# PSUM staging of the edge-sum and transpose tiles in the two-layer GNN kernel, and the PE/ACT handshakes around them

A Trainium2 kernel in raw Bass, reviewed for correctness before it was run.

## The reference

~~~python
import numpy as np
import jax
import jax.numpy as jnp
def _softmax(x, axis=-1):
    return jax.nn.softmax(x, axis=axis)
def _gelu(x):
    return jax.nn.gelu(x, approximate=True)
def _silu(x):
    return jax.nn.silu(x)
def _sigmoid(x):
    return jax.nn.sigmoid(x)
def _layernorm(x, axis=-1, eps=1e-05):
    m = jnp.mean(x, axis=axis, keepdims=True)
    v = jnp.var(x, axis=axis, keepdims=True)
    return (x - m) / jnp.sqrt(v + eps)
def _scatter_add(tgt, idx, src, axis=0):
    return tgt.at[idx].add(src)
def _segment_sum(src, seg, n):
    return jax.ops.segment_sum(src, seg, n)
kernel_name = 'mk_gnn_preln_d2_gnn_r64_58d3a8'
def setup_inputs(seed: int=0):
    np.random.seed(seed)
    _w = jnp.asarray
    def _rec_inputs():
        import jax
        import jax.numpy as jnp
        _gk = jax.random.key(seed)
        x = -0.0005121 + 1.001 * jax.random.normal(jax.random.fold_in(_gk, 1), (100000, 32), jnp.float32)
        src = jax.random.randint(jax.random.fold_in(_gk, 2), (50000,), 0, 100000, jnp.int32)
        dst = jnp.minimum((100000 * jax.random.uniform(jax.random.fold_in(_gk, 3), (50000,)) ** 2.0).astype(jnp.int32), 99999)
        _o = jnp.argsort(dst, stable=True)
        src = src[_o]
        dst = dst[_o]
        edge_attr_3 = 0.000549083 + 1.00031 * jax.random.normal(jax.random.fold_in(_gk, 12), (50000, 3), jnp.float32)
        edge_attr_32 = -9.77346e-05 + 0.999888 * jax.random.normal(jax.random.fold_in(_gk, 13), (50000, 32), jnp.float32)
        edge_attr_5 = -0.000325185 + 1.00005 * jax.random.normal(jax.random.fold_in(_gk, 14), (50000, 5), jnp.float32)
        edge_weight1 = 0.000452788 + 0.999756 * jax.random.normal(jax.random.fold_in(_gk, 16), (50000, 1), jnp.float32)
        return (x, src, dst, edge_attr_3, edge_attr_32, edge_attr_5, edge_weight1)
    x, src, dst, edge_attr_3, edge_attr_32, edge_attr_5, edge_weight1 = _rec_inputs()
    def _L0_gnn_setup():
        import jax, jax.numpy as jnp
        import numpy as np
        import math
        M = 8
        COMBOS = [(0, 0, 0), (0, 1, 1), (1, 0, 1), (1, 1, 0), (1, 1, 1), (2, 1, 1)]
        def _cg_coeff(j1, m1, j2, m2, j3, m3):
            if m3 != m1 + m2:
                return 0.0
            f = math.factorial
            vmin = max(0, j2 - j3 - m1, j1 + m2 - j3)
            vmax = min(j1 + j2 - j3, j1 - m1, j2 + m2)
            pref = (2 * j3 + 1) * f(j3 + j1 - j2) * f(j3 - j1 + j2) * f(j1 + j2 - j3) / f(j1 + j2 + j3 + 1)
            pref *= f(j3 + m3) * f(j3 - m3) * f(j1 - m1) * f(j1 + m1) * f(j2 - m2) * f(j2 + m2)
            s = 0.0
            for v in range(vmin, vmax + 1):
                s += (-1) ** v / (f(v) * f(j1 + j2 - j3 - v) * f(j1 - m1 - v) * f(j2 + m2 - v) * f(j3 - j2 + m1 + v) * f(j3 - j1 - m2 + v))
            return math.sqrt(pref) * s
        def _su2_cg(l1, l2, l3):
            C = np.zeros((2 * l1 + 1, 2 * l2 + 1, 2 * l3 + 1), dtype=np.complex128)
            for m1 in range(-l1, l1 + 1):
                for m2 in range(-l2, l2 + 1):
                    m3 = m1 + m2
                    if -l3 <= m3 <= l3:
                        C[m1 + l1, m2 + l2, m3 + l3] = _cg_coeff(l1, m1, l2, m2, l3, m3)
            return C
        def _qmat(l):
            q = np.zeros((2 * l + 1, 2 * l + 1), dtype=np.complex128)
            for m in range(-l, 0):
                q[l + m, l + abs(m)] = 1 / np.sqrt(2)
                q[l + m, l - abs(m)] = -1j / np.sqrt(2)
            q[l, l] = 1.0
            for m in range(1, l + 1):
                q[l + m, l + abs(m)] = (-1) ** m / np.sqrt(2)
                q[l + m, l - abs(m)] = 1j * (-1) ** m / np.sqrt(2)
            return (-1j) ** l * q
        def _so3_cg(l1, l2, l3):
            C = np.einsum('ij,kl,mn,ikn->jlm', _qmat(l1), _qmat(l2), np.conj(_qmat(l3)).T, _su2_cg(l1, l2, l3))
            assert np.abs(C.imag).max() < 1e-06
            C = C.real
            return C / np.linalg.norm(C)
        CG = {c: jnp.asarray(_so3_cg(*c), dtype=jnp.float32) for c in COMBOS}
        N, E = (100000, 25000)
        ks = jax.random.split(jax.random.key(seed), 6)
        return {'node_irreps': jax.random.normal(ks[0], (N, 4 * M), jnp.float32), 'edge_index': jax.random.randint(ks[1], (2, E), 0, N, dtype=jnp.int32), 'sh0': jax.random.normal(ks[2], (E, 1), jnp.float32), 'sh1': jax.random.normal(ks[3], (E, 3), jnp.float32), 'sh2': jax.random.normal(ks[4], (E, 5), jnp.float32), 'W': jax.random.normal(ks[5], (len(COMBOS), M, M), jnp.float32)}
    _L0_gnn_all = _L0_gnn_setup()
    _L0_gnn_in = {k: v for k, v in _L0_gnn_all.items() if k in ('W',)}
    del _L0_gnn_all
    def _L1_gnn_setup():
        import jax, jax.numpy as jnp
        import numpy as np
        N_NODES = 50000
        N_EDGES = 25000
        D_FEAT = 32
        key = jax.random.key(seed)
        k1, k2, k3, k4 = jax.random.split(key, 4)
        node_feat = jax.random.normal(k1, (N_NODES, D_FEAT), dtype=jnp.float32)
        edge_feat = jax.random.normal(k2, (N_EDGES, D_FEAT), dtype=jnp.float32)
        eps = jnp.zeros((1,), dtype=jnp.float32)
        src = jax.random.randint(k3, (N_EDGES,), 0, N_NODES, dtype=jnp.int64)
        dst = jax.random.randint(k4, (N_EDGES,), 0, N_NODES, dtype=jnp.int64)
        return {'node_feat': node_feat, 'edge_feat': edge_feat, 'eps': eps, 'src': src, 'dst': dst}
    _L1_gnn_all = _L1_gnn_setup()
    _L1_gnn_in = {k: v for k, v in _L1_gnn_all.items() if k in ('eps',)}
    del _L1_gnn_all
    return {'x': x, 'src': src, 'dst': dst, 'edge_attr_3': edge_attr_3, 'edge_attr_32': edge_attr_32, 'edge_attr_5': edge_attr_5, 'edge_weight1': edge_weight1, 'L0_gnn_W': _L0_gnn_in['W'], 'L1_gnn_eps': _L1_gnn_in['eps']}
def reference(x, src, dst, edge_attr_3, edge_attr_32, edge_attr_5, edge_weight1, L0_gnn_W, L1_gnn_eps):
    import jax
    import jax.numpy as jnp
    def _L0_gnn_ref(node_irreps, edge_index, sh0, sh1, sh2, W):
        import jax, jax.numpy as jnp
        import numpy as np
        import math
        M = 8
        COMBOS = [(0, 0, 0), (0, 1, 1), (1, 0, 1), (1, 1, 0), (1, 1, 1), (2, 1, 1)]
        def _cg_coeff(j1, m1, j2, m2, j3, m3):
            if m3 != m1 + m2:
                return 0.0
            f = math.factorial
            vmin = max(0, j2 - j3 - m1, j1 + m2 - j3)
            vmax = min(j1 + j2 - j3, j1 - m1, j2 + m2)
            pref = (2 * j3 + 1) * f(j3 + j1 - j2) * f(j3 - j1 + j2) * f(j1 + j2 - j3) / f(j1 + j2 + j3 + 1)
            pref *= f(j3 + m3) * f(j3 - m3) * f(j1 - m1) * f(j1 + m1) * f(j2 - m2) * f(j2 + m2)
            s = 0.0
            for v in range(vmin, vmax + 1):
                s += (-1) ** v / (f(v) * f(j1 + j2 - j3 - v) * f(j1 - m1 - v) * f(j2 + m2 - v) * f(j3 - j2 + m1 + v) * f(j3 - j1 - m2 + v))
            return math.sqrt(pref) * s
        def _su2_cg(l1, l2, l3):
            C = np.zeros((2 * l1 + 1, 2 * l2 + 1, 2 * l3 + 1), dtype=np.complex128)
            for m1 in range(-l1, l1 + 1):
                for m2 in range(-l2, l2 + 1):
                    m3 = m1 + m2
                    if -l3 <= m3 <= l3:
                        C[m1 + l1, m2 + l2, m3 + l3] = _cg_coeff(l1, m1, l2, m2, l3, m3)
            return C
        def _qmat(l):
            q = np.zeros((2 * l + 1, 2 * l + 1), dtype=np.complex128)
            for m in range(-l, 0):
                q[l + m, l + abs(m)] = 1 / np.sqrt(2)
                q[l + m, l - abs(m)] = -1j / np.sqrt(2)
            q[l, l] = 1.0
            for m in range(1, l + 1):
                q[l + m, l + abs(m)] = (-1) ** m / np.sqrt(2)
                q[l + m, l - abs(m)] = 1j * (-1) ** m / np.sqrt(2)
            return (-1j) ** l * q
        def _so3_cg(l1, l2, l3):
            C = np.einsum('ij,kl,mn,ikn->jlm', _qmat(l1), _qmat(l2), np.conj(_qmat(l3)).T, _su2_cg(l1, l2, l3))
            assert np.abs(C.imag).max() < 1e-06
            C = C.real
            return C / np.linalg.norm(C)
        CG = {c: jnp.asarray(_so3_cg(*c), dtype=jnp.float32) for c in COMBOS}
        N, E = (node_irreps.shape[0], edge_index.shape[1])
        src = node_irreps[edge_index[0]]
        feats = {0: src[:, :M][:, :, None], 1: src[:, M:].reshape(E, M, 3)}
        sh = {0: sh0, 1: sh1, 2: sh2}
        msg = {0: jnp.zeros((E, M, 1), node_irreps.dtype), 1: jnp.zeros((E, M, 3), node_irreps.dtype)}
        for idx, (le, ln, lo) in enumerate(COMBOS):
            base = jnp.einsum('ijk,ei,emj->emk', CG[le, ln, lo], sh[le], feats[ln])
            msg[lo] = msg[lo] + jnp.einsum('io,eik->eok', W[idx], base)
        tgt = edge_index[1]
        agg0 = jax.ops.segment_sum(msg[0].reshape(E, M), tgt, num_segments=N)
        agg1 = jax.ops.segment_sum(msg[1].reshape(E, 3 * M), tgt, num_segments=N)
        return jnp.concatenate([agg0, agg1], axis=1)
    def _L1_gnn_ref(node_feat, edge_feat, eps, src, dst):
        import jax, jax.numpy as jnp
        import numpy as np
        N_NODES = 50000
        N_EDGES = 25000
        D_FEAT = 32
        m = jax.nn.relu(node_feat[src] + edge_feat)
        neigh = jax.ops.segment_sum(m, dst, num_segments=node_feat.shape[0])
        return (1.0 + eps[0]) * node_feat + neigh
    edge_index = jnp.stack([src, dst])
    h = jnp.maximum(_layernorm(x, axis=-1), 0.0)
    x = x + _L0_gnn_ref(h, edge_index, edge_weight1, edge_attr_3, edge_attr_5, L0_gnn_W)
    h = jnp.maximum(_layernorm(x, axis=-1), 0.0)
    x = x + _L1_gnn_ref(h, edge_attr_32, L1_gnn_eps, src, dst)
    return x
_drawn_inputs = setup_inputs
def setup_inputs(seed=0):
    import zlib
    import numpy as np
    out = dict(_drawn_inputs(seed))
    spreads = {}
    factors = {}
    for name, (base, spread) in spreads.items():
        noise = np.random.default_rng([zlib.crc32(name.encode()), seed]).standard_normal(out[name].shape)
        drawn = base * np.exp(spread * noise) if base else spread * noise
        out[name] = jnp.asarray(drawn.astype(out[name].dtype))
    for name, factor in factors.items():
        out[name] = (out[name] * factor).astype(out[name].dtype)
    return out
~~~

## The kernel before

This version failed with a data race:

~~~text
PsumBankConflict: PSUM bank conflict (core 0): PE WRITE(total) and the earlier Activation READ(total) both use PSUM bank 7, partitions 0-31, and nothing orders them: the earlier instruction is Activation instruction #33 and engine PE is only synchronized with Activation instructions through #32. Two engines may not access one 2048-byte PSUM bank within the same 32-partition quadrant at the same time, reads included and whether or not their bytes overlap (here partitions 0-127 on Activation and 0-127 on PE): the bank is one single-ported RAM per partition and the hardware does not arbitrate. On trn2 the NEFF runs to completion and NRT reports TRAINIUM_NC_ERROR_TYPE_PSUM_COLLISION (NRT_EXEC_COMPLETED_WITH_ERR, code 1004), a colliding read can return corrupted data and a colliding Activation or DVE write is mostly dropped; measured for every pairing of a PE write, an Activation read or write and a DVE read or write in one block, clean across quadrants and across banks. Order the two with a semaphore wait, or put them on different banks. (neuron-cc's scheduler fences such pairs, in a pass concourse does not run; Tile serializes the accesses to each PSUM bank.)
Prior Instruction I-1413 : ACT Activation wait:S[l1_total_ready]>=13 out=[dt.float32@sum_ring_set+768:[[896, 128], [1, 64]]] in=[dt.float32@total_set:[[512, 128], [1, 64]], 0, 1, 0] func=ActivationFunctionType.Copy  update:S[l1_total_copied]++1
[cut]
~~~

~~~python
import math
from contextlib import ExitStack
import numpy as np
import concourse.bass as bass
import concourse.mybir as mybir
P = 128
NODES, FEAT, EDGES = 100000, 32, 50000
MULT = 8
SPH = 9
EPS_LN = 1e-5
PAIRS_PER_CHUNK = 7
CHUNK = 2 * PAIRS_PER_CHUNK
CHUNKS_PER_BODY = 2
BODY = CHUNK * CHUNKS_PER_BODY
BODY_PAIRS = BODY // 2
BODIES = -(-EDGES // (P * BODY))
TILES = BODIES * BODY
PAIRS = TILES // 2
SPARE = NODES
PAD_DST = NODES + 2 * P
DENSE_ROWS = 56
DENSE_STEPS = 2 * -(-(PAD_DST + 1) // (2 * P * DENSE_ROWS))
ROWS_PER_PART = DENSE_STEPS * DENSE_ROWS
TABLE = P * ROWS_PER_PART
AHEAD = {1: 2, 2: 6}
COMBOS = [(0, 0, 0), (0, 1, 1), (1, 0, 1), (1, 1, 0), (1, 1, 1), (2, 1, 1)]
def clebsch_gordan():
    f = math.factorial
    def coefficient(j1, m1, j2, m2, j3, m3):
        if m3 != m1 + m2:
            return 0.0
        low = max(0, j2 - j3 - m1, j1 + m2 - j3)
        high = min(j1 + j2 - j3, j1 - m1, j2 + m2)
        pref = (2 * j3 + 1) * f(j3 + j1 - j2) * f(j3 - j1 + j2) * f(j1 + j2 - j3) / f(j1 + j2 + j3 + 1)
        pref *= f(j3 + m3) * f(j3 - m3) * f(j1 - m1) * f(j1 + m1) * f(j2 - m2) * f(j2 + m2)
        s = 0.0
        for v in range(low, high + 1):
            s += (-1) ** v / (f(v) * f(j1 + j2 - j3 - v) * f(j1 - m1 - v) * f(j2 + m2 - v)
                              * f(j3 - j2 + m1 + v) * f(j3 - j1 - m2 + v))
        return math.sqrt(pref) * s
    def su2(l1, l2, l3):
        c = np.zeros((2 * l1 + 1, 2 * l2 + 1, 2 * l3 + 1), dtype=np.complex128)
        for m1 in range(-l1, l1 + 1):
            for m2 in range(-l2, l2 + 1):
                if -l3 <= m1 + m2 <= l3:
                    c[m1 + l1, m2 + l2, m1 + m2 + l3] = coefficient(l1, m1, l2, m2, l3, m1 + m2)
        return c
    def real_basis(l):
        q = np.zeros((2 * l + 1, 2 * l + 1), dtype=np.complex128)
        for m in range(-l, 0):
            q[l + m, l + abs(m)] = 1 / np.sqrt(2)
            q[l + m, l - abs(m)] = -1j / np.sqrt(2)
        q[l, l] = 1.0
        for m in range(1, l + 1):
            q[l + m, l + abs(m)] = (-1) ** m / np.sqrt(2)
            q[l + m, l - abs(m)] = 1j * (-1) ** m / np.sqrt(2)
        return (-1j) ** l * q
    out = {}
    for l1, l2, l3 in COMBOS:
        c = np.einsum("ij,kl,mn,ikn->jlm", real_basis(l1), real_basis(l2),
                      np.conj(real_basis(l3)).T, su2(l1, l2, l3)).real
        out[l1, l2, l3] = (c / np.linalg.norm(c)).astype(np.float32)
    return out
def channel(f):
    return (0, f, 0) if f < MULT else (1, (f - MULT) // 3, (f - MULT) % 3)
def cg_table():
    cg = clebsch_gordan()
    sph = [(0, 0)] + [(1, i) for i in range(3)] + [(2, i) for i in range(5)]
    table = np.zeros((FEAT, FEAT, SPH), np.float32)
    for fi in range(FEAT):
        ln, _, j = channel(fi)
        for fo in range(FEAT):
            lo, _, k = channel(fo)
            for s, (le, i) in enumerate(sph):
                if (le, ln, lo) in cg:
                    table[fi, fo, s] = cg[le, ln, lo][i, j, k]
    return table.reshape(FEAT, FEAT * SPH)
W_BLOCKS = [(0, 3), (1, 1), (2, 4), (5, 5)]
def build(nc, x, src, dst, sh, edge_feat, cg, w_rows, eps, x1, out):
    fp32, i32 = mybir.dt.float32, mybir.dt.int32
    ALU, ACT, AX = mybir.AluOpType, mybir.ActivationFunctionType, mybir.AxisListType
    OUTS = FEAT * SPH
    ds = bass.ds
    with ExitStack() as ctx:
        def sb(name, shape, dt=fp32):
            return ctx.enter_context(nc.sbuf_tensor(name, shape, dt))
        def ps(name, shape):
            return ctx.enter_context(nc.psum_tensor(name, shape, fp32))
        def sem(name):
            return ctx.enter_context(nc.semaphore(name))
        sh_all = sb("sh_all", [P, TILES * SPH])
        edge_all = sb("edge_all", [P, TILES * FEAT])
        dst_int = sb("dst_int", [P, TILES], i32)
        dst_all = sb("dst_all", [P, TILES])
        off_spare = sb("off_spare", [P, TILES])
        row_all = sb("row_all", [P, TILES], i32)
        fetched = sb("fetched", [P, TILES * FEAT])
        ident = sb("ident", [P, P])
        earlier = sb("earlier", [P, 3 * P])
        spare_int = sb("spare_int", [P, 2], i32)
        spare = sb("spare", [P, 2])
        cg_sb = sb("cg_sb", [2 * FEAT, OUTS])
        w_sb = sb("w_sb", [2 * FEAT, len(W_BLOCKS) * MULT])
        mix = sb("mix", [2 * FEAT, OUTS])
        ln_eps = sb("ln_eps", [P, 1])
        gin_scale = sb("gin_scale", [P, 1])
        src_ring = sb("src_ring", [P, BODY], i32)
        gather_ring = sb("gather_ring", [P, BODY, FEAT])
        dst_ring = sb("dst_ring", [P, BODY])
        row_ring = sb("row_ring", [P, BODY], i32)
        sum_ring = sb("sum_ring", [P, BODY, FEAT])
        h_ring = sb("h_ring", [P, BODY, FEAT])
        hT = sb("hT", [2 * FEAT, 2, P])
        same = sb("same", [P, 2, 2, 2 * P])
        msg = sb("msg", [P, 2, 2, FEAT])
        prod = sb("prod", [P, 2, FEAT, SPH])
        junk = sb("junk", [P, 3 * P])
        earlier_n = sb("earlier_n", [P, 2])
        shift = sb("shift", [P, 2])
        ln_sum = sb("ln_sum", [P, CHUNK])
        centred = sb("centred", [P, CHUNK, FEAT])
        square = sb("square", [P, CHUNK, FEAT])
        ln_var = sb("ln_var", [P, CHUNK])
        ln_std = sb("ln_std", [P, CHUNK])
        ln_rstd = sb("ln_rstd", [P, CHUNK])
        normed = sb("normed", [P, CHUNK, FEAT])
        D = DENSE_ROWS
        dx = sb("dx", [P, 2, D, FEAT])
        d_out = sb("d_out", [P, 2, D, FEAT])
        d_cen = sb("d_cen", [P, D, FEAT])
        d_sq = sb("d_sq", [P, D, FEAT])
        d_h = sb("d_h", [P, D, FEAT])
        d_sum = sb("d_sum", [P, D])
        d_var = sb("d_var", [P, D])
        d_std = sb("d_std", [P, D])
        d_rstd = sb("d_rstd", [P, D])
        dstT = [ps(f"dstT{i}", [P, 512]) for i in range(2)]
        hT_ps = ps("hT_ps", [P, 512])
        y = [ps(f"y{i}", [P, 2, 512]) for i in range(2)]
        total = ps("total", [P, 512])
        edges_in = sem("edges_in")
        feat_in = sem("feat_in")
        x1_copied = sem("x1_copied")
        masks_ready = sem("masks_ready")
        consts_step = sem("consts_step")
        consts_ready = sem("consts_ready")
        dst_ready = sem("dst_ready")
        names = ["added", "dstT_ready", "hT_ready", "hT_copied", "y_ready", "y_used", "same_ready",
                 "earlier_ready", "shift_ready", "msg_ready", "total_ready", "total_copied",
                 "ring_dst_ready", "summed", "centred_ready", "square_ready", "var_ready", "std_ready",
                 "rstd_ready", "normed_ready", "chunk_ready", "unrelued", "src0", "src1",
                 "gathered0", "gathered1", "fetched0", "fetched1", "rows_ready", "gather_begun", "add_begun"]
        S = {layer: {n: sem(f"l{layer}_{n}") for n in names} for layer in (1, 2)}
        dn = {n: sem("dense_" + n) for n in ["in0", "in1", "summed", "centred", "square", "var", "std",
                                              "rstd", "h", "out", "stored0", "stored1"]}
        block = ctx.enter_context(nc.Block())
        def wait(eng, s, value):
            if isinstance(value, int) and value <= 0:
                return
            eng.wait_ge(s, value)
        def add_landed(i, pair):
            if isinstance(i, int) and i * BODY_PAIRS + pair < 0:
                return 0
            return i * BODY_PAIRS + pair + 2
        def bodies(eng, body):
            body(0)
            with eng.Fori(1, BODIES) as i:
                body(i)
        def cols(i, k, n, width=1):
            return ds(i * (BODY * width) + k * width, n * width)
        @block.sync
        def _(sp):
            def fetch(layer):
                s = S[layer]
                src_sem = [s["src0"], s["src1"]]
                fetched_sem = [s["fetched0"], s["fetched1"]]
                gathered = [s["gathered0"], s["gathered1"]]
                sp.dma_start(src_ring[:, 0:CHUNK], src[:, 0:CHUNK]).then_inc(src_sem[0], 16)
                with sp.Fori(0, BODIES) as i:
                    for h in range(2):
                        nxt = 1 - h
                        sp.wait_ge(s["gather_begun"], i * 2 + h + 1)
                        sp.dma_start(src_ring[:, nxt * CHUNK:(nxt + 1) * CHUNK],
                                     src[:, cols(i, (h + 1) * CHUNK, CHUNK)]).then_inc(src_sem[nxt], 16)
                        sp.wait_ge(gathered[h], i * (16 * CHUNK) + 16 * CHUNK)
                        sp.dma_start(fetched[:, cols(i, h * CHUNK, CHUNK, FEAT)],
                                     gather_ring[:, h * CHUNK:(h + 1) * CHUNK, :].rearrange("p t f -> p (t f)"))\
                            .then_inc(fetched_sem[h], 16)
                sp.wait_ge(src_sem[0], 16 * (BODIES + 1))
            sp.dma_start(dst_int[:, :], dst).then_inc(edges_in, 16)
            sp.dma_start(cg_sb[0:FEAT, :], cg).then_inc(edges_in, 16)
            sp.dma_start(cg_sb[FEAT:2 * FEAT, :], cg).then_inc(edges_in, 16)
            sp.dma_start(w_sb[:, :], w_rows).then_inc(edges_in, 16)
            sp.dma_start(gin_scale[:, :], eps.to_broadcast([P, 1])).then_inc(edges_in, 16)
            sp.dma_start(sh_all[:, :], sh).then_inc(edges_in, 16)
            sp.dma_start(x1.rearrange("(a b) f -> a (b f)", a=1024),
                         x.rearrange("(a b) f -> a (b f)", a=1024)).then_inc(x1_copied, 16)
            fetch(1)
            sp.dma_start(edge_all[:, :], edge_feat).then_inc(feat_in, 16)
            fetch(2)
        @block.gpsimd
        def _(pool):
            def gather(layer, table, i, h, k):
                s = S[layer]
                t = h * CHUNK + k
                if k == 0:
                    pool.wait_ge(s[f"src{h}"], i * 16 + 16)
                    pool.wait_ge(s[f"fetched{h}"], i * 16)
                    pool.sem_inc(s["gather_begun"], 1)
                pool.indirect_dma_start(gather_ring[:, t, :], None, table,
                                        bass.IndirectOffsetOnAxis(src_ring[:, t:t + 1], 0))\
                    .then_inc(s[f"gathered{h}"], 16)
            def add(layer, table, i, pair):
                s = S[layer]
                pool.wait_ge(s["total_copied"], i * BODY_PAIRS + pair + 1)
                pool.wait_ge(s["added"], i * (32 * BODY_PAIRS) + 32 * pair)
                pool.sem_inc(s["add_begun"], 1)
                for t in (2 * pair, 2 * pair + 1):
                    pool.indirect_dma_start(table, bass.IndirectOffsetOnAxis(row_ring[:, t:t + 1], 0),
                                            sum_ring[:, t, :], None, compute_op=ALU.add)\
                        .then_inc(s["added"], 16)
            def layer_dmas(layer, source, target, wait_for_target):
                ahead = AHEAD[layer]
                with pool.Fori(0, ahead) as i:
                    for t in range(BODY):
                        gather(layer, source, i, t // CHUNK, t % CHUNK)
                wait_for_target()
                with pool.Fori(ahead, BODIES) as i:
                    for pair in range(BODY_PAIRS):
                        for t in (2 * pair, 2 * pair + 1):
                            gather(layer, source, i, t // CHUNK, t % CHUNK)
                        add(layer, target, i - ahead, pair)
                with pool.Fori(BODIES - ahead, BODIES) as i:
                    for pair in range(BODY_PAIRS):
                        add(layer, target, i, pair)
                pool.wait_ge(S[layer]["added"], 32 * PAIRS)
            nc.gpsimd.memset(ident[:, :], 0.0).then_inc(masks_ready, 1)
            nc.gpsimd.memset(earlier[:, :], 1.0).then_inc(masks_ready, 1)
            nc.gpsimd.iota(spare_int[:, :], pattern=[[P, 2]], base=SPARE, channel_multiplier=1)\
                .then_inc(masks_ready, 1)
            pool.wait_ge(masks_ready, 3)
            nc.gpsimd.affine_select(out=ident[:, :], in_=ident[:, :], compare_op=ALU.not_equal, fill=1.0,
                                    base=0, pattern=[[-1, P]], channel_multiplier=1).then_inc(masks_ready, 1)
            for at in (0, 2 * P):
                nc.gpsimd.affine_select(out=earlier[:, at:at + P], in_=earlier[:, at:at + P],
                                        compare_op=ALU.is_gt, fill=0.0, base=0, pattern=[[-1, P]],
                                        channel_multiplier=1).then_inc(masks_ready, 1)
            layer_dmas(1, x, x1, lambda: pool.wait_ge(x1_copied, 16))
            pool.wait_ge(S[1]["fetched0"], 16 * BODIES)
            pool.wait_ge(S[1]["fetched1"], 16 * BODIES)
            def dense_stored():
                pool.wait_ge(dn["stored0"], 16 * (DENSE_STEPS // 2))
                pool.wait_ge(dn["stored1"], 16 * (DENSE_STEPS // 2))
            layer_dmas(2, x1, out, dense_stored)
        @block.scalar
        def _(act):
            def ring_dst(layer, i, h):
                s = S[layer]
                wait(act, s["dstT_ready"], i * BODY_PAIRS + (h - 1) * PAIRS_PER_CHUNK)
                nc.scalar.activation(dst_ring[:, h * CHUNK:(h + 1) * CHUNK],
                                     dst_all[:, cols(i, h * CHUNK, CHUNK)], ACT.Copy)\
                    .then_inc(s["ring_dst_ready"], 1)
            def norm_square(layer, i, h):
                s = S[layer]
                act.wait_ge(s["centred_ready"], i * 2 + h + 1)
                nc.scalar.activation(square[:, :, :], centred[:, :, :], ACT.Square).then_inc(s["square_ready"], 1)
            def norm_std(layer, i, h):
                s = S[layer]
                act.wait_ge(s["var_ready"], i * 2 + h + 1)
                nc.scalar.activation(ln_std[:, :], ln_var[:, :], ACT.Sqrt, bias=ln_eps[:, :],
                                     scale=1.0 / FEAT).then_inc(s["std_ready"], 1)
            def copy_total(layer, i, pair):
                s = S[layer]
                act.wait_ge(s["total_ready"], i * BODY_PAIRS + pair + 1)
                wait(act, s["add_begun"], add_landed(i, pair - BODY_PAIRS))
                slot = 64 * (pair % 2)
                nc.scalar.activation(sum_ring[:, 2 * pair:2 * pair + 2, :],
                                     total[:, slot:slot + 2 * FEAT].rearrange("p (a f) -> p a f", a=2),
                                     ACT.Copy).then_inc(s["total_copied"], 1)
            def copy_hT(i, pair):
                s = S[1]
                act.wait_ge(s["hT_ready"], i * BODY_PAIRS + pair + 1)
                wait(act, s["y_ready"], i * BODY_PAIRS + pair - 1)
                slot = pair % 2
                nc.scalar.activation(hT[:, slot, :], hT_ps[0:2 * FEAT, slot * P:(slot + 1) * P], ACT.Copy)\
                    .then_inc(s["hT_copied"], 1)
            act.wait_ge(consts_ready, 1)
            act.wait_ge(dst_ready, 1)
            def layer1(i):
                ring_dst(1, i, 0)
                norm_square(1, i, 0)
                norm_std(1, i, 0)
                for pair in range(BODY_PAIRS):
                    if pair == 3:
                        ring_dst(1, i, 1)
                        norm_square(1, i, 1)
                        norm_std(1, i, 1)
                    copy_hT(i, pair)
                    if pair:
                        copy_total(1, i, pair - 1)
                copy_total(1, i, BODY_PAIRS - 1)
            bodies(act, layer1)
            act.wait_ge(S[1]["added"], 32 * PAIRS)
            x1_rows = x1.rearrange("(p r) f -> p (r f)", p=P)
            out_rows = out.rearrange("(p r) f -> p (r f)", p=P)
            def dense_load(i, h):
                act.dma_start(dx[:, h, :, :].rearrange("p r f -> p (r f)"),
                              x1_rows[:, ds(i * (2 * D * FEAT) + h * D * FEAT, D * FEAT)])\
                    .then_inc(dn[f"in{h}"], 16)
            dense_load(0, 0)
            dense_load(0, 1)
            def dense(i, last=False):
                for h in range(2):
                    act.wait_ge(dn["centred"], i * 2 + h + 1)
                    nc.scalar.activation(d_sq[:, :, :], d_cen[:, :, :], ACT.Square).then_inc(dn["square"], 1)
                    act.wait_ge(dn["var"], i * 2 + h + 1)
                    nc.scalar.activation(d_std[:, :], d_var[:, :], ACT.Sqrt, bias=ln_eps[:, :],
                                         scale=1.0 / FEAT).then_inc(dn["std"], 1)
                    act.wait_ge(dn["out"], i * 2 + h + 1)
                    act.dma_start(out_rows[:, ds(i * (2 * D * FEAT) + h * D * FEAT, D * FEAT)],
                                  d_out[:, h, :, :].rearrange("p r f -> p (r f)")).then_inc(dn[f"stored{h}"], 16)
                    if not last:
                        dense_load(i + 1, h)
            with act.Fori(0, DENSE_STEPS // 2 - 1) as i:
                dense(i)
            dense(DENSE_STEPS // 2 - 1, last=True)
            act.wait_ge(S[1]["dstT_ready"], PAIRS)
            def relu_message(i, h):
                s = S[2]
                act.wait_ge(s["unrelued"], i * 2 + h + 1)
                wait(act, s["total_ready"], i * BODY_PAIRS + (h - 1) * PAIRS_PER_CHUNK)
                nc.scalar.activation(h_ring[:, h * CHUNK:(h + 1) * CHUNK, :], normed[:, :, :], ACT.Relu)\
                    .then_inc(s["chunk_ready"], 1)
            def layer2(i):
                for h in range(2):
                    ring_dst(2, i, h)
                    norm_square(2, i, h)
                    norm_std(2, i, h)
                    relu_message(i, h)
                    for pair in range(h * PAIRS_PER_CHUNK, (h + 1) * PAIRS_PER_CHUNK):
                        copy_total(2, i, pair)
            bodies(act, layer2)
        @block.vector
        def _(dve):
            bc = lambda ap, shape: ap.to_broadcast(shape)
            nc.vector.memset(ln_eps[:, :], EPS_LN).then_inc(consts_step, 1)
            dve.wait_ge(edges_in, 16 * 6)
            dve.wait_ge(masks_ready, 6)
            cg_v = cg_sb[:, :].rearrange("p (g s) -> p g s", s=SPH)
            mix_v = mix[:, :].rearrange("p (g s) -> p g s", s=SPH)
            w_v = w_sb[:, :].rearrange("p (b o) -> p b o", b=len(W_BLOCKS))
            nc.vector.tensor_tensor(mix_v[:, 0:MULT, :], cg_v[:, 0:MULT, :],
                                    w_v[:, 0, :].unsqueeze(2).to_broadcast([2 * FEAT, MULT, SPH]), ALU.mult)\
                .then_inc(consts_step, 1)
            for blk, s0, s1 in ((1, 0, 1), (2, 1, 4), (3, 4, 9)):
                for k in range(3):
                    nc.vector.tensor_tensor(
                        mix_v[:, MULT + k:FEAT:3, s0:s1], cg_v[:, MULT + k:FEAT:3, s0:s1],
                        w_v[:, blk, :].unsqueeze(2).to_broadcast([2 * FEAT, MULT, s1 - s0]), ALU.mult)\
                        .then_inc(consts_step, 1)
            nc.vector.tensor_copy(dst_all[:, :], dst_int[:, :]).then_inc(consts_step, 1)
            nc.vector.tensor_copy(spare[:, :], spare_int[:, :]).then_inc(consts_step, 1)
            nc.vector.tensor_scalar(gin_scale[:, :], gin_scale[:, :], 1.0, None, ALU.add).then_inc(consts_step, 1)
            dve.wait_ge(consts_step, 14)
            for b in range(2):
                last = nc.vector.tensor_scalar(off_spare[:, b:TILES:2], dst_all[:, b:TILES:2],
                                               spare[:, b:b + 1], None, ALU.subtract)
                last.then_inc(consts_step, 1)
            dve.wait_ge(consts_step, 16)
            dve.sem_inc(consts_ready, 1)
            dve.sem_inc(dst_ready, 1)
            def normalise(layer, i, h):
                s = S[layer]
                c1 = i * 2 + h + 1
                rows = fetched[:, cols(i, h * CHUNK, CHUNK, FEAT)].rearrange("p (t f) -> p t f", f=FEAT)
                wide = [P, CHUNK, FEAT]
                dve.wait_ge(s[f"fetched{h}"], i * 16 + 16)
                nc.vector.tensor_reduce(ln_sum[:, :], rows, axis=AX.X, op=ALU.add).then_inc(s["summed"], 1)
                dve.wait_ge(s["summed"], c1)
                nc.vector.scalar_tensor_tensor(out=centred[:, :, :], in0=ln_sum[:, :].unsqueeze(2).to_broadcast(wide),
                                               scalar=-1.0 / FEAT, in1=rows, op0=ALU.mult, op1=ALU.add)\
                    .then_inc(s["centred_ready"], 1)
                dve.wait_ge(s["square_ready"], c1)
                nc.vector.tensor_reduce(ln_var[:, :], square[:, :, :], axis=AX.X, op=ALU.add)\
                    .then_inc(s["var_ready"], 1)
                dve.wait_ge(s["std_ready"], c1)
                nc.vector.reciprocal(ln_rstd[:, :], ln_std[:, :]).then_inc(s["rstd_ready"], 1)
                dve.wait_ge(s["rstd_ready"], c1)
                if layer == 1:
                    wait(dve, s["hT_ready"], i * BODY_PAIRS + (h - 1) * PAIRS_PER_CHUNK)
                    to, done = h_ring[:, h * CHUNK:(h + 1) * CHUNK, :], s["chunk_ready"]
                else:
                    if not (isinstance(i, int) and i == 0 and h == 0):
                        dve.wait_ge(s["chunk_ready"], c1 - 1)
                    to, done = normed[:, :, :], s["normed_ready"]
                nc.vector.scalar_tensor_tensor(out=to, in0=centred[:, :, :], scalar=0.0,
                                               in1=ln_rstd[:, :].unsqueeze(2).to_broadcast(wide),
                                               op0=ALU.max, op1=ALU.mult).then_inc(done, 1)
                if layer == 2:
                    feats = edge_all[:, cols(i, h * CHUNK, CHUNK, FEAT)].rearrange("p (t f) -> p t f", f=FEAT)
                    dve.wait_ge(s["normed_ready"], c1)
                    nc.vector.tensor_tensor(normed[:, :, :], normed[:, :, :], feats, ALU.add)\
                        .then_inc(s["unrelued"], 1)
            def compare(layer, i, pair):
                s = S[layer]
                slot = pair % 2
                dve.wait_ge(s["dstT_ready"], i * BODY_PAIRS + pair + 1)
                wait(dve, s["total_ready"], i * BODY_PAIRS + pair - 1)
                for b in range(2):
                    last = nc.vector.tensor_scalar(same[:, slot, b, :], dstT[slot][:, 0:2 * P],
                                                   dst_all[:, cols(i, 2 * pair + b, 1)], None, ALU.is_equal)
                last.then_inc(s["same_ready"], 1)
            def count_earlier(i, pair):
                s = S[1]
                slot = pair % 2
                for b in range(2):
                    n = (b + 1) * P
                    last = nc.vector.scalar_tensor_tensor(
                        out=junk[:, b * P:b * P + n], in0=dstT[slot][:, 0:n], scalar=dst_all[:, cols(i, 2 * pair + b, 1)],
                        in1=earlier[:, b * P:b * P + n], op0=ALU.is_equal, op1=ALU.mult,
                        accum_out=earlier_n[:, b:b + 1])
                    last.then_inc(s["earlier_ready"], 1)
            def layer1(i):
                normalise(1, i, 0)
                s = S[1]
                for pair in range(BODY_PAIRS):
                    if pair == 3:
                        normalise(1, i, 1)
                    slot = pair % 2
                    q1 = i * BODY_PAIRS + pair + 1
                    t2 = cols(i, 2 * pair, 2)
                    dve.wait_ge(s["dstT_ready"], q1)
                    count_earlier(i, pair)
                    compare(1, i, pair)
                    dve.wait_ge(s["earlier_ready"], i * (2 * BODY_PAIRS) + 2 * pair + 2)
                    nc.vector.scalar_tensor_tensor(out=shift[:, :], in0=earlier_n[:, :], scalar=0.0,
                                                   in1=off_spare[:, t2], op0=ALU.is_gt, op1=ALU.mult)\
                        .then_inc(s["shift_ready"], 1)
                    dve.wait_ge(s["y_ready"], q1)
                    sph = sh_all[:, cols(i, 2 * pair, 2, SPH)].rearrange("p (t o s) -> p t o s", t=2, o=1)
                    nc.vector.tensor_tensor(prod[:, :, :, :],
                                            y[slot][:, :, 0:OUTS].rearrange("p t (g s) -> p t g s", s=SPH),
                                            sph.to_broadcast([P, 2, FEAT, SPH]), ALU.mult)\
                        .then_inc(s["y_used"], 1)
                    dve.wait_ge(s["shift_ready"], q1)
                    nc.vector.tensor_tensor(row_all[:, t2], dst_all[:, t2], shift[:, :], ALU.subtract)
                    wait(dve, s["add_begun"], add_landed(i, pair - BODY_PAIRS))
                    nc.vector.tensor_tensor(row_ring[:, 2 * pair:2 * pair + 2], dst_all[:, t2], shift[:, :],
                                            ALU.subtract).then_inc(s["rows_ready"], 1)
                    dve.wait_ge(s["y_used"], q1)
                    nc.vector.tensor_reduce(msg[:, slot, :, :], prod[:, :, :, :], axis=AX.X, op=ALU.add)\
                        .then_inc(s["msg_ready"], 1)
            bodies(dve, layer1)
            wide = [P, D, FEAT]
            def dense(i):
                for h in range(2):
                    k1 = i * 2 + h + 1
                    dve.wait_ge(dn[f"in{h}"], i * 16 + 16)
                    nc.vector.tensor_reduce(d_sum[:, :], dx[:, h, :, :], axis=AX.X, op=ALU.add)\
                        .then_inc(dn["summed"], 1)
                    dve.wait_ge(dn["summed"], k1)
                    nc.vector.scalar_tensor_tensor(out=d_cen[:, :, :], in0=d_sum[:, :].unsqueeze(2).to_broadcast(wide),
                                                   scalar=-1.0 / FEAT, in1=dx[:, h, :, :],
                                                   op0=ALU.mult, op1=ALU.add).then_inc(dn["centred"], 1)
                    dve.wait_ge(dn["square"], k1)
                    nc.vector.tensor_reduce(d_var[:, :], d_sq[:, :, :], axis=AX.X, op=ALU.add)\
                        .then_inc(dn["var"], 1)
                    dve.wait_ge(dn["std"], k1)
                    nc.vector.reciprocal(d_rstd[:, :], d_std[:, :]).then_inc(dn["rstd"], 1)
                    dve.wait_ge(dn["rstd"], k1)
                    nc.vector.scalar_tensor_tensor(out=d_h[:, :, :], in0=d_cen[:, :, :], scalar=0.0,
                                                   in1=d_rstd[:, :].unsqueeze(2).to_broadcast(wide),
                                                   op0=ALU.max, op1=ALU.mult).then_inc(dn["h"], 1)
                    dve.wait_ge(dn["h"], k1)
                    wait(dve, dn[f"stored{h}"], i * 16)
                    nc.vector.scalar_tensor_tensor(out=d_out[:, h, :, :], in0=d_h[:, :, :],
                                                   scalar=gin_scale[:, :], in1=dx[:, h, :, :],
                                                   op0=ALU.mult, op1=ALU.add).then_inc(dn["out"], 1)
            with dve.Fori(0, DENSE_STEPS // 2) as i:
                dense(i)
            dve.wait_ge(feat_in, 16)
            dve.wait_ge(S[1]["total_ready"], PAIRS)
            dve.wait_ge(S[1]["added"], 32 * PAIRS)
            def ring_rows(i, h):
                wait(dve, S[2]["add_begun"], add_landed(i, (h - 1) * PAIRS_PER_CHUNK - 1))
                nc.vector.tensor_copy(row_ring[:, h * CHUNK:(h + 1) * CHUNK], row_all[:, cols(i, h * CHUNK, CHUNK)])\
                    .then_inc(S[2]["rows_ready"], 1)
            def layer2(i):
                for h in range(2):
                    normalise(2, i, h)
                    ring_rows(i, h)
                    for pair in range(h * PAIRS_PER_CHUNK, (h + 1) * PAIRS_PER_CHUNK):
                        compare(2, i, pair)
            bodies(dve, layer2)
        @block.tensor
        def _(pe):
            def spread_dst(layer, i, pair):
                s = S[layer]
                slot = pair % 2
                if pair % PAIRS_PER_CHUNK == 0:
                    pe.wait_ge(s["ring_dst_ready"], i * 2 + pair // PAIRS_PER_CHUNK + 1)
                wait(pe, s["same_ready"], i * BODY_PAIRS + pair - 1)
                for b in range(2):
                    t = 2 * pair + b
                    last = nc.tensor.matmul(dstT[slot][:, b * P:(b + 1) * P],
                                            dst_ring[:, t:t + 1].to_broadcast([P, P]), ident[:, :],
                                            start=True, stop=True)
                last.then_inc(s["dstT_ready"], 1)
            def expand(i, pair):
                s = S[1]
                slot = pair % 2
                nc.tensor.transpose(hT_ps[0:2 * FEAT, slot * P:(slot + 1) * P],
                                    h_ring[:, 2 * pair:2 * pair + 2, :].rearrange("p t f -> p (t f)"),
                                    ident[:, :]).then_inc(s["hT_ready"], 1)
                pe.wait_ge(s["hT_copied"], i * BODY_PAIRS + pair + 1)
                wait(pe, s["y_used"], i * BODY_PAIRS + pair - 1)
                for b in range(2):
                    rows = slice(b * FEAT, (b + 1) * FEAT)
                    last = nc.tensor.matmul(y[slot][:, b, 0:OUTS], hT[rows, slot, :], mix[rows, :],
                                            start=True, stop=True)
                last.then_inc(s["y_ready"], 1)
            def combine(layer, i, pair):
                s = S[layer]
                slot = pair % 2
                pe.wait_ge(s["same_ready"], i * BODY_PAIRS + pair + 1)
                if layer == 1:
                    pe.wait_ge(s["msg_ready"], i * BODY_PAIRS + pair + 1)
                wait(pe, s["total_copied"], i * BODY_PAIRS + pair - 1)
                for a in range(2):
                    to = total[:, 64 * slot + a * FEAT:64 * slot + (a + 1) * FEAT]
                    for b in range(2):
                        m = msg[:, slot, b, :] if layer == 1 else h_ring[:, 2 * pair + b, :]
                        last = nc.tensor.matmul(to, same[:, slot, b, a * P:(a + 1) * P], m,
                                                start=(b == 0), stop=(b == 1))
                last.then_inc(s["total_ready"], 1)
            pe.wait_ge(consts_ready, 1)
            def layer1(i):
                for pair in range(BODY_PAIRS):
                    if pair % PAIRS_PER_CHUNK == 0:
                        pe.wait_ge(S[1]["chunk_ready"], i * 2 + pair // PAIRS_PER_CHUNK + 1)
                    wait(pe, S[1]["hT_copied"], i * BODY_PAIRS + pair - 1)
                    spread_dst(1, i, pair)
                    expand(i, pair)
                    if pair:
                        combine(1, i, pair - 1)
                combine(1, i, BODY_PAIRS - 1)
            bodies(pe, layer1)
            pe.wait_ge(S[1]["total_copied"], PAIRS)
            pe.wait_ge(S[1]["same_ready"], PAIRS)
            def layer2(i):
                for h in range(2):
                    for pair in range(h * PAIRS_PER_CHUNK, (h + 1) * PAIRS_PER_CHUNK):
                        spread_dst(2, i, pair)
                        if pair % PAIRS_PER_CHUNK == 0:
                            pe.wait_ge(S[2]["chunk_ready"], i * 2 + h + 1)
                        else:
                            combine(2, i, pair - 1)
                    combine(2, i, (h + 1) * PAIRS_PER_CHUNK - 1)
            bodies(pe, layer2)
def kernel(x, src, dst, edge_attr_3, edge_attr_32, edge_attr_5, edge_weight1, L0_gnn_W, L1_gnn_eps):
    import concourse.bacc as bacc
    from concourse.bass_utils import run_bass_kernel_spmd
    def padded(a, rows, fill=0):
        a = np.asarray(a)
        out = np.full((rows,) + a.shape[1:], fill, a.dtype)
        out[:len(a)] = a
        return out
    slots = P * TILES
    src_cols = np.zeros((P, TILES + CHUNK), np.int32)
    src_cols[:, :TILES] = padded(src, slots).reshape(P, TILES)
    sh = np.concatenate([np.asarray(edge_weight1), np.asarray(edge_attr_3), np.asarray(edge_attr_5)], axis=1)
    w = np.asarray(L0_gnn_W)
    w_rows = np.stack([np.stack([w[W_BLOCKS[b][channel(f)[0]], channel(f)[1]] for b in range(len(W_BLOCKS))])
                       for f in range(FEAT)]).reshape(FEAT, -1)
    arrays = {
        "x": padded(x, TABLE),
        "src": src_cols,
        "dst": padded(dst, slots, PAD_DST).reshape(P, TILES),
        "sh": padded(sh, slots).reshape(P, TILES * SPH),
        "edge_feat": padded(edge_attr_32, slots).reshape(P, TILES * FEAT),
        "cg": cg_table(),
        "w_rows": np.concatenate([w_rows, w_rows]),
        "eps": np.asarray(L1_gnn_eps).reshape(1, 1),
    }
    nc = bacc.Bacc("TRN2", target_bir_lowering=False, num_devices=1)
    feeds, args = {}, []
    for name, a in arrays.items():
        feeds[f"in_{name}"] = np.ascontiguousarray(a)
        args.append(nc.dram_tensor(f"in_{name}", a.shape, mybir.dt.from_np(a.dtype), kind="ExternalInput").ap())
    x1 = nc.dram_tensor("x1", (TABLE, FEAT), mybir.dt.float32, kind="Internal").ap()
    out = nc.dram_tensor("out", (TABLE, FEAT), mybir.dt.float32, kind="ExternalOutput").ap()
    build(nc, *args, x1, out)
    result = run_bass_kernel_spmd(nc, [feeds], core_ids=[0])
    return result.results[0]["out"][:NODES]
~~~

## The change

The kernel runs two message-passing layers in direct Bass. Gathered rows are normalised, messages with equal destinations are summed per pair of 128-edge tiles by a matmul into `total`, ScalarE copies the sums to `sum_ring`, and accumulating indirect DMAs add them to the node table. This version treats `total` and `hT_ps` as single buffers, since each is one PSUM bank. TensorE therefore waits for ScalarE's copy of the previous pair before it writes the bank again.

~~~diff
--- before.py
+++ after.py
@@ -272,18 +272,17 @@
             def copy_total(layer, i, pair):
                 s = S[layer]
                 act.wait_ge(s["total_ready"], i * BODY_PAIRS + pair + 1)
                 wait(act, s["add_begun"], add_landed(i, pair - BODY_PAIRS))
-                slot = 64 * (pair % 2)
                 nc.scalar.activation(sum_ring[:, 2 * pair:2 * pair + 2, :],
-                                     total[:, slot:slot + 2 * FEAT].rearrange("p (a f) -> p a f", a=2),
+                                     total[:, 0:2 * FEAT].rearrange("p (a f) -> p a f", a=2),
                                      ACT.Copy).then_inc(s["total_copied"], 1)
             def copy_hT(i, pair):
                 s = S[1]
                 act.wait_ge(s["hT_ready"], i * BODY_PAIRS + pair + 1)
                 wait(act, s["y_ready"], i * BODY_PAIRS + pair - 1)
                 slot = pair % 2
-                nc.scalar.activation(hT[:, slot, :], hT_ps[0:2 * FEAT, slot * P:(slot + 1) * P], ACT.Copy)\
+                nc.scalar.activation(hT[:, slot, :], hT_ps[0:2 * FEAT, 0:P], ACT.Copy)\
                     .then_inc(s["hT_copied"], 1)
             act.wait_ge(consts_ready, 1)
             act.wait_ge(dst_ready, 1)
             def layer1(i):
@@ -508,9 +507,9 @@
                 last.then_inc(s["dstT_ready"], 1)
             def expand(i, pair):
                 s = S[1]
                 slot = pair % 2
-                nc.tensor.transpose(hT_ps[0:2 * FEAT, slot * P:(slot + 1) * P],
+                nc.tensor.transpose(hT_ps[0:2 * FEAT, 0:P],
                                     h_ring[:, 2 * pair:2 * pair + 2, :].rearrange("p t f -> p (t f)"),
                                     ident[:, :]).then_inc(s["hT_ready"], 1)
                 pe.wait_ge(s["hT_copied"], i * BODY_PAIRS + pair + 1)
                 wait(pe, s["y_used"], i * BODY_PAIRS + pair - 1)
@@ -524,11 +523,11 @@
                 slot = pair % 2
                 pe.wait_ge(s["same_ready"], i * BODY_PAIRS + pair + 1)
                 if layer == 1:
                     pe.wait_ge(s["msg_ready"], i * BODY_PAIRS + pair + 1)
-                wait(pe, s["total_copied"], i * BODY_PAIRS + pair - 1)
+                wait(pe, s["total_copied"], i * BODY_PAIRS + pair)
                 for a in range(2):
-                    to = total[:, 64 * slot + a * FEAT:64 * slot + (a + 1) * FEAT]
+                    to = total[:, a * FEAT:(a + 1) * FEAT]
                     for b in range(2):
                         m = msg[:, slot, b, :] if layer == 1 else h_ring[:, 2 * pair + b, :]
                         last = nc.tensor.matmul(to, same[:, slot, b, a * P:(a + 1) * P], m,
                                                 start=(b == 0), stop=(b == 1))
@@ -537,9 +536,9 @@
             def layer1(i):
                 for pair in range(BODY_PAIRS):
                     if pair % PAIRS_PER_CHUNK == 0:
                         pe.wait_ge(S[1]["chunk_ready"], i * 2 + pair // PAIRS_PER_CHUNK + 1)
-                    wait(pe, S[1]["hT_copied"], i * BODY_PAIRS + pair - 1)
+                    wait(pe, S[1]["hT_copied"], i * BODY_PAIRS + pair)
                     spread_dst(1, i, pair)
                     expand(i, pair)
                     if pair:
                         combine(1, i, pair - 1)
~~~

## The check

The check is the build for the chip, then a run in the instruction-level simulator with its race detector on. The run must end, and the outputs must be finite and agree with the reference within bounds. The ways it can end:

A. it passes
B. a data race: two accesses to the same memory (SBUF, PSUM or DRAM) that nothing orders, a PSUM bank conflict among them
C. a semaphore race: a wait that different increments can meet, or an increment or clear that is not ordered with a wait and can change what the wait sees
D. deadlock or hang: instructions wait on each other for ever, whether the build finds the cycle, the simulator stops, or the run times out
E. NaN or inf turns up in an output or on the way
F. wrong values: finite, but they differ from the reference by more than the check allows
G. a read of memory that was never written or still holds another tile's data, or an access out of bounds
H. the build refuses the kernel: no space, an operand or instruction that the hardware rules do not allow, or a check of the builder such as low-precision accumulation
I. the chip stops the program with an error

## The review, before the run

**PSUM bank 7, `total`.** PE writes it in `combine`; ACT reads it in `copy_total`. The PSUM page of the Trainium skill says two engines must be kept apart per bank and quadrant, not per address, so half-bank slots gave no protection.

The old wait `pair - 1` was usually masked. `combine(pair-1)` follows `expand(pair)`, whose `hT_copied` wait comes after `copy_total(pair-2)` in ACT order. Only the back-to-back `combine(12)`, `combine(13)` at the end of a body was bare, which matches the reported `total_ready>=13`.

Now `wait(pe, s["total_copied"], i * BODY_PAIRS + pair)` makes pair q wait for q copies, that is, through q-1. Pair 0 of body i waits for 14·i, all earlier bodies. Layer 2 starts behind `pe.wait_ge(S[1]["total_copied"], PAIRS)`.

**Does the stricter wait deadlock?**
- Layer 1, end of body: `combine(13)` needs `copy_total(12)`. That needs `combine(12)`, already issued, and `add_begun` ≥ (i-1)·14+14, all adds of body i-1 begun.
- Pool reaches those adds while gathering body i+1, which depends only on SP and on older copies.
- `copy_total(i,13)` needs `add_begun` ≥ 14·i+1. That is `add(i,0)`, which of ACT's copies needs only `copy_total(i,0)` and older ones.
- Layer 2: `combine(7)` needs `copy_total(6)`, which ACT issues before `ring_dst(h=1)`, and PE has already issued `combine(6)`. No cycle.
- The tail loops issue the last 2 and 6 bodies of adds, so `add_begun` reaches 196.

**Other banks** (8 in total: 1+1+1+2+2+1).
- `hT_ps`: `expand` waits `hT_copied` ≥ pair+1 before its y matmuls, so the next transpose follows the copy. One slot suffices, and reader and writer both use `0:P`.
- `dstT[slot]`: PE waits `same_ready` ≥ pair-1, so pair-2's DVE reads are done. `count_earlier` precedes `compare` on DVE, so `same_ready` covers both. 14 is even, so parity carries over bodies.
- `y[slot]`: guarded by `y_used` ≥ pair-1, with one bank per b.
- Accumulation in `total`: a=0 finishes before a=1's `start` clears the bank's bits. Bits are cleared, not data, so the read of both halves is good.

**SBUF reuse.**
- `hT` is guarded by `y_ready`; `same` and `msg` by `total_ready` ≥ pair-1.
- `sum_ring` and `row_ring` are guarded by `add_landed`. The +2 means the next add has begun, so the earlier one has landed.
- `add` never waits for `rows_ready`. In layer 1 the `row_ring` write precedes the `msg_ready` reduce; in layer 2 `ring_rows` precedes `compare`. Both reach `total_copied`.
- `dst_ring` and `h_ring` are guarded by `dstT_ready`, `hT_ready` and `total_ready` seven pairs back.
- `fetched`, `src_ring` and `gather_ring` across layers are closed by `added` ≥ 32·196, `fetched0/1` ≥ 16·14 and the final `src_sem[0]` wait.

**Semaphore counts.** `edges_in` has six loads against 96. `masks_ready` is 6, `consts_step` 14 then 16. Each chunk gives 14·16 on `gathered`, with no second chunk in flight on it. Dense stores give 7 per slot against `DENSE_STEPS // 2` = 7.

**DRAM.** Layer 1 gathers `x` and adds into `x1` after `x1_copied`. Layer 2 gathers `x1` and adds into `out` after both `stored` waits.

The two accumulating DMAs of a pair are unordered with each other. The DMA page of the Trainium skill warns that overlapping accumulates lose data. Here duplicates within a pair go to spare rows 100000+128·b+p, and `earlier` for b=1 covers all of tile 0, so the rows are disjoint. Pads go to 100256, inside the 100352-row table.

**Numerics.** Destination ids are below 2^24. The CG/W blocks match `COMBOS`, and the normalisation, ReLU and 1+eps placement match the reference. Zero pad rows have rstd 1/sqrt(eps), finite.

**Least trusted place.** The unordered pair of indirect adds in `add`: the earlier run may have stopped before any add was issued. A detector that took an indirect write as the whole table would object, though by actual rows it is clean.

A 84%, B 7%, C 2%, D 2%, E 0.5%, F 2.5%, G 1%, H 0.5%, I 0.5%

Forecast: A.

## The result

The version passed the check.

## Why

**`total`, one PSUM bank.** PE writes it in `combine` and ACT reads it in `copy_total`. The earlier run decides what was wrong. Its prior instruction waits for `l1_total_ready>=13` and writes `sum_ring` at 768 = 12·64, so it is `copy_total` for pair 12 of body 0.

Counting ACT's activations in body 0 gives `copy_hT` for pair 13 as #32 and that `copy_total` as #33. These are the two numbers in the message. The next PE write is `combine` for pair 13, which then waited only for 12 copies.

Now `wait(pe, s["total_copied"], i * BODY_PAIRS + pair)` makes it wait for 13. Pair q of the whole layer waits for q copies, so the bank has been read through pair q-1. Pair 0 of a later body waits for 14·i, and layer 2 begins behind `pe.wait_ge(S[1]["total_copied"], PAIRS)`.

The same wait serves layer 2, where the old value was too weak more often. There `spread_dst` follows DVE's `same_ready` within a chunk and gives PE no ACT progress. Apart from `total_copied` itself, PE's waits for ACT stand only at chunk starts.

Two slips, neither run, show how exact the value is:
- With `pair - 1` and a single slot, PE could overwrite sums that ACT had not yet copied.
- With `pair + 1`, `combine` would wait for a copy of its own result. In PE order the wait stands before the matmuls whose last one raises `total_ready`. ACT's `copy_total` waits for that increment, so pair 0 would never start.

**The stricter wait and the adds.** `combine` for pair 13 needs `copy_total` for pair 12, whose producer PE has already issued. That copy also needs `add_begun` at 14·i, meaning all adds of body i-1 have begun. Pool reaches those adds in layer 1 while it gathers body i+1, or in its tail loop when i is the last body, and of ACT's copies they need only older ones. No cycle results, and the run ended.

**`hT_ps`.** Writer and reader both use `0:P`. In `expand`, `pe.wait_ge(s["hT_copied"], i * BODY_PAIRS + pair + 1)` already holds PE until ACT has copied this pair, so the next transpose cannot overtake the copy. The raised wait in `layer1` repeats that bound. By the code, this part of the edit was not needed; no run separates it. The SBUF tile `hT` keeps its two slots, which match its guard `y_ready` at `pair - 1`.

**Accumulation in `total`.** The loop over `b` is inside the loop over `a`, so the first half is finished before the second half's `start` clears the bank's written bits. The data stay. With the loops swapped, the second half's `start` would clear the first half's bits, and the first half's second matmul would overwrite instead of add. That form was not run.

**The two indirect adds of a pair.** Nothing orders one against the other. `earlier` sends every repeated destination of the pair to a spare row of its own, 100000 + 128·b + p, so their rows are disjoint. Successive pairs are ordered by `pool.wait_ge(s["added"], i * (32 * BODY_PAIRS) + 32 * pair)`.

**Not settled.** The pass shows the detector accepted the two adds, not by which rule. No run shows whether moving both copies to offset 0 was needed. By the code, the stricter `total_copied` wait alone would remove the reported conflict.

## On a chip

The pass says nothing of timing, and a chip run is not shown. In `expand` the two `y` matmuls start at partitions 0 and 32, so they may run together as different row tiles; the Trainium skill's PSUM page warns against two row tiles writing one bank at the same time, and `y` gives each `b` its own bank. That the paired adds are safe on a chip rests on the code keeping their rows disjoint.

## The review in hindsight

The forecast was right. The deciding step was that the new wait makes "pair q wait for q copies, that is, through q-1", followed by the check at the body's start and end and by the search for a cycle through `add_begun`.

One statement is too broad: "Only the back-to-back `combine(12)`, `combine(13)` at the end of a body was bare". It rests on `expand`, which only layer 1 has. In layer 2, between the chunk starts, PE waits for DVE in `spread_dst` and for nothing from ACT except `total_copied`. The old value therefore left the combines of pairs 1 to 6 and 8 to 13 bare there too. The new wait covers them because `combine` is shared, so the conclusion stands, but the masking should have been traced for each layer.

The doubt over the paired adds was worked out by rows and kept small, which the pass bears out.

## What to carry to other kernels

Two column halves of one PSUM bank are not two buffers when one engine writes and another reads: the tool demands an order per bank and quadrant, whether or not the bytes overlap. When such a double buffer becomes a single one, check that item q, counted from 0, waits for q releases; one fewer leaves the race wherever no other wait covers it, and one more makes the writer wait for its own result. Trace every caller of the shared helper, since a wait that hides the gap in one loop may be absent in another.
